# A change to a kernel

A Trainium2 kernel in raw Bass. Each change is traced through the code before it is run; then its result is given, and at the end why.

## The inputs

The reference program's inputs, by name, type and shape:

~~~text
x: float32 [64, 256, 256]
ctx_768: float32 [64, 77, 192]
L0_xattn_Wq: float32 [256, 512]
L0_xattn_Wk: float32 [192, 512]
L0_xattn_Wv: float32 [192, 512]
L0_xattn_Wo: float32 [512, 256]
L0_xattn_bo: float32 [256]
L0_ffn_sim_matrix: float32 [256, 16]
L0_ffn_gates: float32 [16]
L0_ffn_q_proj: float32 [16, 256, 64]
L0_ffn_k_proj: float32 [16, 256, 64]
L0_ffn_v_proj: float32 [16, 256, 64]
L0_ffn_o_proj: float32 [16, 64, 256]
~~~

## The kernel

This version passes the check below. Parts that the changes do not touch are left out, as marked.

~~~python
import concourse.bass as bass
from concourse import mybir
from concourse.alu_op_type import AluOpType as ALU
from contextlib import ExitStack
F32 = mybir.dt.float32
F32R = mybir.dt.float32r
U32 = mybir.dt.uint32
ACT = mybir.ActivationFunctionType
AX = mybir.AxisListType
def xattn_moe_kernel(nc, x, ctx_in, Wq, Wk, Wv, Wo, bo, sim_matrix, gates, q_proj, k_proj, v_proj, o_proj, out, rw_dram):
    B, T, C = x.shape
    NC, DC = ctx_in.shape[1:]
    P = 128
    NT = T // P
    CC = C // P
    INNER = Wq.shape[1]
    D = 64
    H = INNER // D
    HC = INNER // P
    GB = 3
    GROUPS = (B + GB - 1) // GB
    KEYS = GB * NC
    KP = KEYS + KEYS % 2
    TK = KP // 2
    HN = H * NC
    PC = (HN + P - 1) // P
    REST = HN - (PC - 1) * P
    E = sim_matrix.shape[1]
    QKV = 3 * D
    EP = E // 2
# ... lines 31 to 37 left out
    A_BANKS = 3
# ... lines 39 to 51 left out
    B_XT, B_QKV = 0, 2
    B_FILLS, B_BANKS = B_QKV + NT * EP, 3
    C_QK, C_S, C_PT, C_PV = 0, 1, 2, 3
# ... lines 55 to 65 left out
    def at(per_batch, n, which):
        return per_batch * n + which + 1
# ... lines 68 to 109 left out
    with es:
        def sb(name, shape, dt=F32):
            return es.enter_context(nc.sbuf_tensor(name, shape, dt))
        def split(name, shape):
            return sb(name + "_hi", shape, F32R), sb(name + "_lo", shape, F32R)
        def sem(name):
            return es.enter_context(nc.semaphore(name))
# ... lines 117 to 135 left out
        x2_tiles = [x2_first, *[late_tiles[:, k * NT * C:(k + 1) * NT * C].rearrange("p (t c) -> p t c", t=NT) for k in range(2)]]
# ... lines 137 to 147 left out
        both = sb("both", [P, 2, 2, KP], F32R)
        only = sb("only", [P, 2, 2, KP], F32R)
        draft = sb("draft", [P, 2, 4 * C], F32R)
        gq = sb("gq", [P, HC, CC, 2, 2 * NC], F32R)
        uo = sb("uo", [P, PC, 2, C], F32R)
        s_max = sb("s_max", [P, 2 * NT, HB])
        pT_hi = sb("pT_hi", [P, PC * T], F32R)
        pT_lo = sb("pT_lo", [P, PC * T], F32R)
        pT = [w_[:, :].rearrange("p (a b) -> p a b", a=PC) for w_ in (pT_hi, pT_lo)]
        p_sum = sb("p_sum", [P, 2, 2, NT, HB])
        x2T = split("x2T", [P, CC, T])
        rw_all = sb("rw_all", [P, EP, T])
# ... lines 160 to 174 left out
        q_rows = sb("q_rows", [P, T], F32R)
        m2 = sb("m2", [P, NT])
        p2_sum = sb("p2_sum", [P, 2, NT])
        mix = sb("mix", [P, EP, T])
        mixs = split("mixs", [P, EP, T])
        y = mix[:, EP - NT:EP, :]
        rwT = mix[0:E, 0, :]
# ... lines 182 to 191 stand in the diff
        banks_a = [es.enter_context(nc.psum_tensor(f"bank_a{k}", [P, 512], F32)) for k in range(A_BANKS)]
        banks_b = [es.enter_context(nc.psum_tensor(f"bank_b{k}", [P, 512], F32)) for k in range(B_BANKS)]
        banks_c = [es.enter_context(nc.psum_tensor(f"bank_c{k}", [P, 512], F32)) for k in range(2)]
        def bank_a(slot):
            return banks_a[A_ORDER.index(slot) % A_BANKS]
        def first_bank(kind, f):
            return banks_a[OPENING.index((kind, f)) % A_BANKS]
# ... lines 199 to 206 left out
        def bank_pt(n, k):
            return bank_a(f"PT{k}") if n else first_bank("pT", k)
        def bank_b(fill):
# ... lines 210 to 216 stand in the diff
        y_fill, y_evac = sem("y_fill"), sem("y_evac")
        ct_fill, ct_hi, ct_evac = sem("ct_fill"), sem("ct_hi"), sem("ct_evac")
        kv_fill, kv_hi, kv_evac = sem("kv_fill"), sem("kv_hi"), sem("kv_evac")
        g_fill, g_hi, g_evac = sem("g_fill"), sem("g_hi"), sem("g_evac")
        u_fill, u_hi, u_evac = sem("u_fill"), sem("u_hi"), sem("u_evac")
        g_in, u_in = sem("g_in"), sem("u_in")
        draft_out = [sem(f"draft_out{k}") for k in range(4)]
        first_out = [sem(f"first_out{k}") for k in range(FIRST_Dblock)]
        wq_fill, wq_hi = sem("wq_fill"), sem("wq_hi")
        b_fill, b_hi, b_evac = sem("b_fill"), sem("b_hi"), sem("b_evac")
        rT_fill, y2_fill, y2_evac = sem("rT_fill"), sem("y2_fill"), sem("y2_evac")
        c_fill, c_hi, c_evac = sem("c_fill"), sem("c_hi"), sem("c_evac")
        x_in, ct_in, y_out = sem("x_in"), sem("ct_in"), sem("y_out")
        ln_stats = [sem(f"ln_stats{k}") for k in (1, 2)]
        ln_var = [sem(f"ln_var{k}") for k in (1, 2)]
        ln_pow = [sem(f"ln_pow{k}") for k in (1, 2)]
        ln_done = [sem(f"ln_done{k}") for k in (1, 2)]
        rn_step = sem("rn_step")
        xb_ready = sem("xb_ready")
        s_max_ready, p_exp, p_sum_ready, p_ready = sem("s_max_ready"), sem("p_exp"), sem("p_sum_ready"), sem("p_ready")
        top_ready, idx_ready = sem("top_ready"), sem("idx_ready")
        pool_step = sem("pool_step")
        g_ready, e_ready, w_ready, w_sum_ready = sem("g_ready"), sem("e_ready"), sem("w_ready"), sem("w_sum_ready")
# ... lines 240 to 246 stand in the diff
        pad_done = sem("pad_done")
        uo_rows = [sem(f"uo_rows{k}") for k in range(HB)]
        acc_opened = sem("acc_opened")
        ln_shift = [sem(f"ln_shift{k}") for k in (1, 2)]
        passed = sem("passed")
# ... lines 252 to 257 left out
        u_dram = nc.dram_tensor("u_dram", (GROUPS, GB, HN, 2 * C), F32, kind="Internal").ap()
        def apart(eng):
            eng.sem_inc(passed, 1)
        SP_COLS = EP * T // 2
        stage = [*[mix[:, k * EP // 2:(k + 1) * EP // 2, :].rearrange("p a b -> p (a b)") for k in range(2)],
# ... lines 263 to 265 left out
        def proj_piece(ep):
            cols = slice(E + 2 * ep * QKV, E + 2 * (ep + 1) * QKV)
            loads = [(lambda s, k=k: s[:, 0:2 * QKV * CC].rearrange("p (k e x) -> p k e x", k=3, e=2)[:, k, :, :],
                      w_[2 * ep:2 * ep + 2, :, :].rearrange("e (p a) d -> p e (a d)", a=CC))
                     for k, w_ in enumerate((q_proj, k_proj, v_proj))]
# ... lines 271 to 273 left out
        def output_piece(k):
            heads = slice(k * HB, (k + 1) * HB)
            hi = wo[:, heads, :].rearrange("p a b -> p (a b)")
            return ([(lambda s, r=r: s[r * D:(r + 1) * D, 0:HB * C].rearrange("p (h c) -> p h c", h=HB),
                      Wo.rearrange("(h d) c -> d h c", h=H)[:, heads, :]) for r in range(2)],
                    [(hi, lambda s: s[:, 0:HB * C])],
                    [(hi[rows, e * C:(e + 1) * C], hi[rows, e * C:(e + 1) * C], lambda s, rows=rows, e=e: s[rows, e * C:(e + 1) * C])
                     for e in range(HB) for rows in [slice(D, P) if e % 2 == 0 else slice(0, D)]])
        def chunked_piece(dst, src, n):
            cols = n * src.shape[2]
            hi, lo = [t.rearrange("p a b -> p (a b)") for t in dst]
            return ([(lambda s: s[:, 0:cols].rearrange("p (a b) -> p a b", a=n), src)], [(hi, lambda s: s[:, 0:cols])],
                    [(lo, hi, lambda s: s[:, 0:cols])])
        def context_piece(dst, src):
            hi, lo = dst
# ... lines 289 to 313 left out
        def _(sp):
            def load_x(n):
                if n:
                    sp.wait_ge(xb_ready, at(1, n - 1, 0))
                    sp.wait_ge(ln_done[0], at(NT, n - 1, NT - 1))
                sp.dma_start(xt[:, :, :], x[n, :, :].rearrange("(t p) c -> p t c", p=P)).then_inc(x_in, 16)
            def load_ctx(gm):
                if gm:
                    sp.wait_ge(ct_fill, at(1, gm - 1, 0))
                rows = ctx_in[GB * gm:min(GB * gm + GB, B), :, :].rearrange("b k d -> (b k) d")
                for k in range(2):
                    keys = slice(k * TK, min((k + 1) * TK, rows.shape[0]))
                    count = keys.stop - keys.start
                    if count > 0:
                        sp.dma_start(ct[0:count, k, 0:DC], rows[keys, :]).then_inc(ct_in, 16)
                        sp.dma_start(ct[0:count, k, DC:2 * P], rows[keys, P:DC]).then_inc(ct_in, 16)
            def store_g(gm, f):
                sp.wait_ge(g_evac, at(H, gm, f))
# ... lines 332 to 336 left out
            def store_u(gm, f):
                hc, slot, at_k = f // 2, (H + f) % FIRST_Dblock, DRAFT[SLOT["u", f]]
                src, out_sem = (dblock[at_k], draft_out[at_k]) if gm else (first_dblock[slot], first_out[slot])
                sp.wait_ge(u_evac, at(H, gm, f))
                for b, k0, k1, row in u_rows(f):
                    if gm or b:
                        sp.dma_start(u_dram[gm, b, :, :].rearrange("(h k) x -> k h x", h=H)[k0:k1, 2 * hc:2 * hc + 2, :],
                                     src[row:row + k1 - k0, :].bitcast(F32).rearrange("p (h x) -> p h x", h=2)
                                     ).then_inc(out_sem, 16)
            def first_u(f):
                sp.wait_ge(u_evac, at(H, 0, f))
                for e, row, chunk, p0, count in first_rows(f):
                    sp.dma_start(uo[p0:p0 + count, chunk, :, :].rearrange("p l c -> p (l c)").bitcast(F32),
                                 first_dblock[(H + f) % FIRST_Dblock][row:row + count, e * 2 * C:(e + 1) * 2 * C].bitcast(F32)
                                 ).then_inc(uo_rows[f // 2], 16)
            def load_g(n):
                gm, b = n // GB, n % GB
                if gm:
                    for k in range(4):
                        if stored(k, step_of(gm, "g", H - 1), SLOT["g", H - 1], True):
                            sp.wait_ge(draft_out[k], stored(k, step_of(gm, "g", H - 1), SLOT["g", H - 1], True))
                else:
                    for k in range(FIRST_Dblock):
                        sp.wait_ge(first_out[k], first_stored(H)[k])
                sp.wait_ge(s_fill, at(2 * NT, n - 1, 3))
                sp.dma_start(gq[:, :, :, :, :].rearrange("p a b c d -> p (a b c d)").bitcast(F32), g_dram[gm, b, :, :]).then_inc(g_in, 16)
            def load_u(n):
                gm, b = n // GB, n % GB
                if gm:
                    for k in range(4):
                        sp.wait_ge(draft_out[k], stored(k, step_of(gm, "u", H - 1), SLOT["u", H - 1], True))
                else:
                    for k in range(FIRST_Dblock):
                        sp.wait_ge(first_out[k], first_stored(2 * H)[k])
                sp.wait_ge(y_fill, at(1, n - 1, 0))
                full = (PC - 1) * P
                sp.dma_start(uo[:, 0:PC - 1, :, :].rearrange("p a b c -> p a (b c)").bitcast(F32),
                             u_dram[gm, b, 0:full, :].rearrange("(a p) x -> p a x", p=P)).then_inc(u_in, 16)
# ... lines 375 to 382 stand in the diff
                    held = [p for p in range(k) if STAGE[p] == STAGE[k]]
                    if held:
                        sp.wait_ge(wt_ready, held[-1] + 1)
                    elif STAGE[k] >= 3:
                        sp.wait_ge(wq_twice, 2 * CC)
                    for view, src in PIECES[k][0]:
                        sp.dma_start(view(stage[STAGE[k]]), src).then_inc(wt_in[STAGE[k]], 16)
            load_weights(range(0, 1))
            load_x(0)
            sp.dma_start(wq_rows[:, :, :], Wq.rearrange("(a p) i -> p a i", p=P)).then_inc(wq_in, 16)
# ... lines 393 to 395 left out
            sp.dma_start(sim_raw[:, :, :], sim_matrix.rearrange("(p a) e -> p a e", a=CC)).then_inc(small_in, 16)
            sp.dma_start(sig[:, :], gates.partition_broadcast(P)).then_inc(small_in, 16)
            sp.dma_start(bo_all[:, :], bo.partition_broadcast(P)).then_inc(small_in, 16)
# ... lines 399 to 433 left out
            for kind, f in (("rows", 0), ("u", 0), ("u", 1), ("rows", 2), ("u", 2), ("u", 3), ("rows", 4), ("rows", 6), ("u", 4), ("u", 5),
                            ("u", 6), ("u", 7)):
                if kind == "rows":
# ... lines 437 to 456 left out
            load_u(2)
            load_x(3)
            turn(0, "L1")
# ... lines 460 to 466 stand in the diff
                nc.tensor.matmul(dst, lhs[1], rhs[0], start=start, stop=False)
                nc.tensor.matmul(dst, lhs[0], rhs[1], start=False, stop=False)
                return nc.tensor.matmul(dst, lhs[0], rhs[0], start=False, stop=stop)
            def part(pair, *at_):
                return [t[at_] for t in pair]
            def freed(slot, i):
                for back in range(A_BANKS, 3 * len(A_ORDER), A_BANKS):
# ... lines 474 to 478 left out
                    elif held == "Y":
                        if on(at_step + 1) and at_step >= 0:
                            return pe.wait_ge(y_evac, at(1, at_step + 1, 0))
# ... lines 482 to 490 left out
            def first_taken(kind, f):
                if kind == "xT":
                    pe.wait_ge(xt_evac, at(1, f, 0))
                elif kind == "y":
                    pe.wait_ge(y_evac, at(1, 0, 0))
                elif kind == "s":
                    pe.wait_ge(p_exp, at(2 * NT, f // (2 * NT), f % (2 * NT)))
                elif kind == "pT":
# ... lines 499 to 545 left out
            def j_k(gm, hc):
# ... lines 547 to 549 left out
                context_product(bank_job(gm, "k", hc)[:, keys], wk, slice(hc * P, (hc + 1) * P), keys).then_inc(kv_fill, 1)
            def j_v(gm, hc):
                weights(gm, W_V)
                keys = slice(0, KP)
                context_product(bank_job(gm, "v", hc)[:, keys], wv, slice(hc * P, (hc + 1) * P), keys).then_inc(kv_fill, 1)
            def j_g(gm, f):
# ... lines 556 to 559 left out
                for e in range(2):
                    dst, w_ = bank_job(gm, "g", f)[:, e * KP:e * KP + keys.stop], wq[:, 2 * hc + e, cc * P:(cc + 1) * P]
# ... lines 562 to 564 left out
            def j_u(gm, f):
# ... lines 566 to 569 left out
                for e in range(2):
                    dst, w_ = bank_job(gm, "u", f)[0:keys.stop - keys.start, e * C:(e + 1) * C], wo[:, 2 * hc + e, :]
# ... lines 572 to 574 left out
            def a_s(n, j):
                half, t = j // 2, j % 2
# ... lines 577 to 587 left out
            def a_pT(n, k):
                if k == 0:
                    pe.wait_ge(p_ready, at(2, n, 1))
                for t, chunk in ([(0, c) for c in range(PC - 1)], [(t, PC - 1) for t in range(NT)], [(1, c) for c in range(PC - 1)])[k]:
                    rows, col = (REST, t) if chunk == PC - 1 else (P, chunk)
# ... lines 593 to 595 left out
            def a_y(n, t):
# ... lines 597 to 605 left out
                for chunk in range(PC):
                    rows = slice(0, REST if chunk == PC - 1 else P)
                    last = product(bank_a("Y")[:, t * C:(t + 1) * C],
                                   [w_[rows, chunk, t * P:(t + 1) * P] for w_ in pT],
                                   [uo[rows, chunk, k, :] for k in range(2)], chunk == 0, chunk == PC - 1)
                if t == NT - 1:
                    last.then_inc(y_fill, 1)
            def query_weights():
                pe.wait_ge(wq_twice, 2 * CC)
                for k in range(HB):
                    for e in range(2):
                        for cc in range(CC):
                            last = nc.tensor.transpose((banks_b[1:3] + banks_c)[k][:, e * C + cc * P:e * C + (cc + 1) * P],
# ... lines 619 to 627 left out
            def b_qkv(n, j):
                fill, ep, t = B_QKV + j, j // NT, j % NT
                ring_b(n, fill)
                weights(n, W_QKV + ep)
                if ep == 0:
# ... lines 633 to 635 left out
                lo = 0 if ep == 0 else E + 2 * ep * QKV
                cols = slice(lo, E + 2 * (ep + 1) * QKV)
                for cc in range(CC):
                    last = product(bank_b(fill)[:, 0:cols.stop - lo], part(x2T, slice(None), cc, slice(t * P, (t + 1) * P)),
                                   part(wqkv, slice(None), cc, cols), cc == 0, cc == CC - 1)
# ... lines 641 to 647 stand in the diff
                last.then_inc(c_fill, 1)
            def c_s(n):
                pe.wait_ge(rwT_ready, at(1, n, 0))
# ... lines 651 to 658 stand in the diff
                pe.wait_ge(p2_ready, at(NT, n, NT - 1))
                for k in range(3):
                    last = nc.tensor.transpose(bank_c(C_PT)[:, k * P:(k + 1) * P], p2[:, k * P:(k + 1) * P], ident[:, :])
                last.then_inc(c_fill, 1)
            def c_rT(n):
# ... lines 664 to 667 left out
                for t in range(NT):
                    last = nc.tensor.transpose(bank_rT[0:E, t * P:(t + 1) * P], rw[:, t, :], ident[:, :])
                last.then_inc(rT_fill, 1)
            def c_pv(n):
# ... lines 672 to 692 stand in the diff
                for cc in range(CC):
                    last = nc.tensor.matmul(bank_b(0)[:, 0:E], ones[:, :], sim_sq[:, cc, :], start=cc == 0, stop=cc == CC - 1)
                last.then_inc(sim_norm, 1)
            pe.wait_ge(consts, 4)
            for k, (kind, f) in enumerate(OPENING):
# ... lines 698 to 717 left out
                elif kind == "pT":
# ... lines 719 to 736 left out
            def step(i):
                nxt, ahead, now, before, earlier = i + 2, i + 1, i, i - 1, i - 2
                def do(n, fn, *k):
                    if on(n):
                        fn(n, *k)
                def fill(slot, n, fn, *k):
                    if on(n):
                        freed(slot, i)
                        fn(n, *k)
                do(before, b_qkv, 6)
# ... lines 747 to 765 stand in the diff
                fill("PT1", ahead, a_pT, 1)
                do(before, b_qkv, 13)
                fill("PT2", ahead, a_pT, 2)
# ... lines 769 to 771 left out
                do(now, b_xT, 0)
                do(now, b_xT, 1)
                turn(i, "M1")
# ... lines 775 to 785 stand in the diff
                turn(i, "L1")
                do(now, b_qkv, 3)
                do(before, c_pv)
# ... lines 789 to 826 left out
        def _(act):
            copy = ACT.Copy
# ... lines 829 to 838 left out
            def a_xT(n):
                act.wait_ge(xt_fill, at(1, n, 0))
                nc.scalar.activation(xT[0][:, :, :].rearrange("p a b -> p (a b)"), bank_xt(n)[:, :], copy).then_inc(xt_hi, 1)
            keys = slice(0, KEYS)
            def j_ct(gm):
# ... lines 844 to 849 left out
                nc.scalar.activation(cT[1][D:P, 1, keys], src[D:P, 1, keys], copy).then_inc(ct_hi, 1)
            def stacks(src, k, cols):
# ... lines 852 to 854 left out
                nc.scalar.activation(both[0:D, k, 1, cols], src[D:P, cols], copy).then_inc(kv_hi, 1)
# ... lines 856 to 871 left out
            def draft_free(gm, kind, f):
# ... lines 873 to 881 left out
                if at_k >= 2 and on(i - 2):
                    act.wait_ge(y2_fill, at(1, i - 2, 0))
                return dblock[at_k]
            def j_g(gm, f):
# ... lines 886 to 892 left out
                nc.scalar.activation(dst[:, 0], src.rearrange("p h (b k) -> p h b k", b=GB), copy).then_inc(g_hi, 1)
            def first_g(f):
# ... lines 895 to 900 left out
                nc.scalar.activation(dst[:, 0, :, 1:GB], src[:, :, NC:KEYS].rearrange("p h (b k) -> p h b k", b=GB - 1), copy).then_inc(g_hi, 1)
            def j_u(gm, f):
# ... lines 903 to 912 left out
                nc.scalar.activation(dst[:, 0], bank_job(gm, "u", f)[0:TK, :].rearrange("p (h c) -> p h c", h=2), copy).then_inc(u_hi, 1)
            def a_exp(n, j):
                half, t = j // 2, j % 2
# ... lines 916 to 921 left out
            def a_pT(n, k):
                act.wait_ge(pt_fill, at(3, n, k))
                if k == 1:
                    nc.scalar.activation(pT[0][0:REST, PC - 1, :], bank_pt(n, 1)[0:REST, 0:T], copy).then_inc(pt_hi, 1)
                else:
                    t = k // 2
                    nc.scalar.activation(pT[0][:, 0:PC - 1, t * P:(t + 1) * P],
                                         bank_pt(n, k)[:, :].rearrange("p (a b) -> p a b", a=PC - 1), copy).then_inc(pt_hi, 1)
            def b_xT(n, t):
                act.wait_ge(b_fill, b_at(n, B_XT + t))
                nc.scalar.activation(x2T[0][:, :, t * P:(t + 1) * P], bank_b(B_XT + t)[:, 0:CC * P].rearrange("p (a b) -> p a b", a=CC),
                                     copy).then_inc(b_hi, 1)
# ... lines 934 to 936 left out
            def b_first(n, t):
# ... lines 938 to 943 left out
                for e in range(2):
                    last = nc.scalar.activation(acc[:, t, e, :], bank_b(B_QKV + t)[:, E + e * QKV:E + (e + 1) * QKV], copy,
# ... lines 946 to 957 left out
            def ln2_b(n):
# ... lines 959 to 962 left out
                if n > 1:
                    act.wait_ge(mix_lo, at(4, n - 2, 1))
                ln_b(1, n, x2_tiles[n % 3], x2n)
            def c_part(n, fill, dst, src):
                act.wait_ge(c_fill, c_at(n, fill))
                nc.scalar.activation(dst, src, copy).then_inc(c_hi, 1)
            def c_qk(n):
# ... lines 970 to 978 stand in the diff
                    act.wait_ge(c_evac, c_read(n, C_S) - NT + 1 + t)
# ... lines 980 to 989 stand in the diff
                    act.wait_ge(mix_lo, at(4, n - 1, 0))
                nc.scalar.activation(rwT[:, :], bank_rT[0:E, 0:T], copy).then_inc(rwT_ready, 1)
                act.wait_ge(rwT_ready, at(1, n, 0))
                nc.scalar.dma_start(rw_dram[:, :], rwT[:, :]).then_inc(rwT_out, 16)
            def c_rw(n):
                act.wait_ge(rwT_out, 16 * (n + 1))
                if n:
                    act.wait_ge(mix_ready, at(4, n - 1, 3))
                else:
                    act.wait_ge(wt_ready, len(PIECES))
                for k in range(2):
                    nc.scalar.dma_start(rw_all[k * D:(k + 1) * D, :, :],
                                        rw_dram[:, :].rearrange("(a k) t -> k a t", k=2)[k].partition_broadcast(D)).then_inc(rw_all_in, 16)
            def c_pv(n):
# ... lines 1004 to 1009 stand in the diff
                if kind == "ct":
                    j_ct(f)
                    if f == 0:
# ... lines 1013 to 1028 left out
                elif kind == "pT":
# ... lines 1030 to 1050 left out
            def step(i):
                nxt, ahead, now, before, earlier = i + 2, i + 1, i, i - 1, i - 2
                def do(n, fn, *k):
                    if on(n):
                        fn(n, *k)
# ... lines 1056 to 1126 left out
        def _(dve):
# ... lines 1128 to 1168 left out
            def ln2_a(n):
                dve.wait_ge(y_evac, at(1, n, 0))
# ... lines 1171 to 1181 left out
            def flat(pair, *at_):
                return [t[at_].rearrange("p a b -> p (a b)") for t in pair]
            def a_xT(n):
                hi, lo = flat(xT, slice(None), slice(None), slice(None))
                dve.wait_ge(xt_hi, at(1, n, 0))
                V.tensor_tensor(lo, bank_xt(n)[:, :], hi.bitcast(F32), ALU.subtract).then_inc(xt_evac, 1)
# ... lines 1188 to 1205 left out
            def first_g(f):
                src = bank_job(0, "g", f)[:, 0:2 * KP].rearrange("p (h x) -> p h x", h=2)
                hi, lo = [gq[:, f // 2, f % 2, k, :].rearrange("p (h k) -> p h k", h=2) for k in range(2)]
                V.tensor_tensor(lo, src[:, :, 0:NC], hi.bitcast(F32), ALU.subtract)
                dst = first_dblock[f % FIRST_Dblock][:, 0:GB * 4 * NC].rearrange("p (b l h k) -> p l h b k", b=GB, l=2, h=2)
                V.tensor_tensor(dst[:, 1, :, 1:GB], src[:, :, NC:KEYS].rearrange("p h (b k) -> p h b k", b=GB - 1),
                                dst[:, 0, :, 1:GB].bitcast(F32), ALU.subtract).then_inc(g_evac, 1)
            def j_g(gm, f):
# ... lines 1214 to 1219 left out
                V.tensor_tensor(dst[:, 1], src.rearrange("p h (b k) -> p h b k", b=GB), dst[:, 0].bitcast(F32),
                                ALU.subtract).then_inc(g_evac, 1)
            def j_u(gm, f):
                dve.wait_ge(u_hi, at(H, gm, f))
                dst = (dblock[DRAFT[SLOT["u", f]]] if gm else first_dblock[(H + f) % FIRST_Dblock])[0:TK, :].rearrange("p (h l c) -> p l h c", h=2, l=2)
                V.tensor_tensor(dst[:, 1], bank_job(gm, "u", f)[0:TK, :].rearrange("p (h c) -> p h c", h=2), dst[:, 0].bitcast(F32),
                                ALU.subtract).then_inc(u_evac, 1)
# ... lines 1227 to 1230 left out
            def a_psum(n, half):
                dve.wait_ge(p_exp, at(2 * NT, n, 2 * half + 1))
                if n:
                    dve.wait_ge(p_ready, at(2, n - 1, half))
                V.reciprocal(p_sum[:, half, 1, :, :], p_sum[:, half, 0, :, :]).then_inc(p_sum_ready, 1)
            def a_pT(n, k):
                dve.wait_ge(pt_hi, at(3, n, k))
                if k == 1:
                    V.tensor_tensor(pT[1][0:REST, PC - 1, :], bank_pt(n, 1)[0:REST, 0:T], pT[0][0:REST, PC - 1, :].bitcast(F32),
                                    ALU.subtract).then_inc(pt_evac, 1)
                else:
                    cols = slice(k // 2 * P, (k // 2 + 1) * P)
                    V.tensor_tensor(pT[1][:, 0:PC - 1, cols], bank_pt(n, k)[:, :].rearrange("p (a b) -> p a b", a=PC - 1),
                                    pT[0][:, 0:PC - 1, cols].bitcast(F32), ALU.subtract).then_inc(pt_evac, 1)
            def a_y(n):
                dve.wait_ge(y_fill, at(1, n, 0))
                dve.wait_ge(xb_ready, at(1, n, 0))
                V.tensor_tensor(x2_tiles[n % 3][:, :, :].rearrange("p a b -> p (a b)"), bank_a("Y")[:, :],
                                xb[:, :, :].rearrange("p a b -> p (a b)"), ALU.add).then_inc(y_evac, 1)
            def b_xT(n, t):
                dve.wait_ge(b_hi, at(NT, n, t))
                V.tensor_tensor(x2T[1][:, :, t * P:(t + 1) * P], bank_b(B_XT + t)[:, 0:CC * P].rearrange("p (a b) -> p a b", a=CC),
                                x2T[0].bitcast(F32)[:, :, t * P:(t + 1) * P], ALU.subtract).then_inc(b_evac, 1)
            def b_z(n, t):
# ... lines 1255 to 1257 left out
                V.scalar_tensor_tensor(z[:, t, :], bank_b(B_QKV + t)[:, 0:E], rn[:, 2, t:t + 1], sig[:, :],
                                       ALU.mult, ALU.subtract).then_inc(top_ready, 1)
# ... lines 1260 to 1271 left out
            def b_wsum(n):
                dve.wait_ge(w_ready, at(1, n, 0))
                V.tensor_reduce(w_sum[:, 0, :], w[:, :, :], AX.X, ALU.add).then_inc(w_sum_ready, 1)
                dve.wait_ge(w_sum_ready, at(2, n, 0))
                V.reciprocal(w_sum[:, 1, :], w_sum[:, 0, :]).then_inc(w_sum_ready, 1)
            def b_qkv(n, j):
                fill, ep, t = B_QKV + j, j // NT, j % NT
                dve.wait_ge(b_fill, b_at(n, fill))
                for k in range(2):
                    e = 2 * ep + k
                    src = bank_b(fill)[:, k * QKV:(k + 1) * QKV]
                    if ep == 1:
# ... lines 1284 to 1286 left out
                    V.scalar_tensor_tensor(acc[:, t, k, :], src, rw[:, t, e:e + 1], acc[:, t, k, :],
                                           ALU.mult, ALU.add).then_inc(b_evac, 1)
            def c_part(n, fill, which, pair, src):
                dve.wait_ge(c_hi, at(2, n, which))
# ... lines 1291 to 1297 stand in the diff
                dve.wait_ge(c_fill, c_at(n, C_S))
                apart(dve)
                for t in range(NT):
                    keys = slice(t * P, t * P + (t + 1) * P)
                    V.tensor_tensor_reduce(out=p2[:, keys], in0=bank_c(C_S)[:, keys], in1=causal[:, T - (t + 1) * P:T],
# ... lines 1303 to 1309 stand in the diff
                dve.wait_ge(p2_sum_ready, at(1, n, 0))
                for t in range(NT):
                    keys = slice(t * P, t * P + (t + 1) * P)
                    V.tensor_scalar(p2[:, keys], p2[:, keys], p2_sum[:, 1, t:t + 1], None, ALU.mult).then_inc(p2_ready, 1)
            def c_mix(n, j):
# ... lines 1315 to 1327 stand in the diff
                    if kind == "ct":
                        j_ct(gm)
                    elif kind == "k":
# ... lines 1331 to 1337 left out
            def step(i):
                nxt, ahead, now, before, earlier = i + 2, i + 1, i, i - 1, i - 2
                def do(n, fn, *k):
                    if on(n):
                        fn(n, *k)
# ... lines 1343 to 1355 left out
                do(nxt, ln1_a)
                do(now, b_norm, 1)
                do(ahead, a_psum, 1)
# ... lines 1359 to 1365 stand in the diff
                do(ahead, a_pT, 1)
                do(before, b_qkv, 13)
                do(ahead, a_pT, 2)
# ... lines 1369 to 1376 left out
                do(before, c_qk)
                do(now, b_z, 1)
                do(now, b_top)
# ... lines 1380 to 1385 stand in the diff
                turn(i, "M3")
                do(before, c_pT)
                do(now, b_qkv, 2)
                do(now, b_qkv, 3)
                do(before, c_mix, 0)
                do(before, c_mix, 1)
# ... lines 1392 to 1398 stand in the diff
                dve.wait_ge(small_in, 48)
                V.tensor_tensor(sim_sq[:, :, :], sim_raw[:, :, :], sim_raw[:, :, :], ALU.mult).then_inc(sim_step, 1)
            def sim_sums():
                dve.wait_ge(sim_norm, 1)
                V.tensor_copy(sim_n[:, :], bank_b(0)[:, 0:E]).then_inc(sim_norm, 1)
            def sim_gates():
# ... lines 1405 to 1414 left out
                V.tensor_tensor(wsim[1][:, :, :], sim_sq[:, :, :], wsim[0].bitcast(F32)[:, :, :], ALU.subtract).then_inc(sim_step, 1)
                dve.wait_ge(sig_step, 1)
                V.tensor_scalar(half_e[:, :], half_e[:, :], 1.0, None, ALU.add).then_inc(sig_step, 1)
# ... lines 1418 to 1503 left out
        def _(pool):
            G = nc.gpsimd
            CHAIN = 9
            G.memset(ident[:, :], 0.0).then_inc(pool_step, 1)
            G.memset(causal[:, :], 0.0).then_inc(pool_step, 1)
            G.iota(iota_i[:, :], pattern=[[1, E]], base=0, channel_multiplier=0).then_inc(pool_step, 1)
# ... lines 1510 to 1512 left out
            G.affine_select(out=causal[:, :], in_=causal[:, :], compare_op=ALU.is_ge, fill=MASKED, base=P,
                            pattern=[[-1, T]], channel_multiplier=1).then_inc(pool_step, 1)
            G.tensor_copy(iota[:, :], iota_i[:, :]).then_inc(pool_step, 1)
# ... lines 1516 to 1525 left out
            def power(n, k):
# ... lines 1527 to 1534 left out
                G.tensor_tensor(dst, src, expo[:, 0:m], ALU.pow).then_inc(ln_pow[k], 1)
                pool.wait_ge(ln_pow[k], at(1, n, 0))
                G.tensor_tensor(shift[k][:, :], minus[k][:, :], pow_out[k][:, 0, :], ALU.mult).then_inc(ln_shift[k], 1)
            def a_xb(n):
# ... lines 1539 to 1541 left out
                else:
                    pool.wait_ge(y_evac, at(1, n - 1, 0))
                G.tensor_tensor(xb[:, :, :], xt[:, :, :], bo_all[:, :].unsqueeze(1).to_broadcast([P, NT, C]),
                                ALU.add).then_inc(xb_ready, 1)
            def b_route_1(n):
                pool.wait_ge(top_ready, at(4, n, 3))
                apart(pool)
                G.tensor_scalar(z_top[:, :], top[:, :, 0], 0.0, None, ALU.max).then_inc(pool_step, 1)
                G.tensor_scalar(g[:, :, :], z[:, :, :], 0.0, None, ALU.max).then_inc(pool_step, 1)
                G.tensor_scalar(busy[:, :], top[:, :, 0], 0.0, 2.0 * E, ALU.is_gt, ALU.mult).then_inc(pool_step, 1)
                G.tensor_scalar(act_on[:, :, :], z[:, :, :], 0.0, None, ALU.is_gt).then_inc(pool_step, 1)
                pool.wait_ge(pool_step, chain(n, 1))
                G.tensor_tensor(g[:, :, :], g[:, :, :], z_top[:, :].unsqueeze(2).to_broadcast([P, NT, E]),
                                ALU.subtract).then_inc(g_ready, 1)
                pool.wait_ge(pool_step, chain(n, 2))
                G.tensor_tensor(wanted[:, :, :], iota[:, :].unsqueeze(1).to_broadcast([P, NT, E]),
                                busy[:, :].unsqueeze(2).to_broadcast([P, NT, E]), ALU.subtract).then_inc(pool_step, 1)
            def b_route_2(n):
                pool.wait_ge(idx_ready, at(3, n, 2))
                pool.wait_ge(pool_step, chain(n, 4))
                G.tensor_tensor(off[:, :, :, :], wanted[:, :, :].unsqueeze(2).to_broadcast([P, NT, 2, E]),
                                idxf[:, :, 0:2].unsqueeze(3).to_broadcast([P, NT, 2, E]), ALU.subtract).then_inc(pool_step, 1)
                pool.wait_ge(pool_step, chain(n, 5))
                G.tensor_scalar(picks[:, :, :, :], off[:, :, :, :], 0.0, None, ALU.is_equal).then_inc(pool_step, 1)
                for k in range(2):
                    pool.wait_ge(pool_step, chain(n, 6 + k))
                    G.tensor_tensor(act_on[:, :, :], act_on[:, :, :], picks[:, :, k, :], ALU.add).then_inc(pool_step, 1)
            def b_w(n):
                pool.wait_ge(pool_step, chain(n, 8))
                pool.wait_ge(e_ready, at(1, n, 0))
                G.tensor_tensor(w[:, :, :], w[:, :, :], act_on[:, :, :], ALU.mult).then_inc(w_ready, 1)
            def b_rw(n):
# ... lines 1574 to 1576 left out
                G.tensor_tensor(rw[:, :, :], w[:, :, :], w_sum[:, 1, :].unsqueeze(2).to_broadcast([P, NT, E]),
                                ALU.mult).then_inc(rw_ready, 1)
            def b_sum(n, t):
                pool.wait_ge(b_evac, b_read(n, B_QKV + NT * (EP - 1) + t))
                if n:
                    pool.wait_ge(v2_ready, at(2, n - 1, 1))
                    pool.wait_ge(c_fill, c_at(n - 1, C_QK))
                pool.wait_ge(rwT_out, 16 * (n + 1))
# ... lines 1585 to 1597 stand in the diff
                G.tensor_tensor(part, part, p_sum[:, half, 1, :, :].unsqueeze(3).to_broadcast([P, NT, HB, NC]),
                                ALU.mult).then_inc(p_ready, 1)
            def c_mix(n, j):
                if j == 2:
                    pool.wait_ge(draft_out[3], stored(3, n + 1, "E3", True))
                pool.wait_ge(mix_hi, at(4, n, j))
                G.tensor_tensor(mixs[1][:, 2 * j:2 * j + 2, :], mix[:, 2 * j:2 * j + 2, :],
                                mixs[0].bitcast(F32)[:, 2 * j:2 * j + 2, :], ALU.subtract).then_inc(mix_lo, 1)
            def step(i):
                nxt, ahead, now, before, earlier = i + 2, i + 1, i, i - 1, i - 2
# ... lines 1608 to 1614 stand in the diff
                do(ahead, a_p, 1)
                do(nxt, power, 0)
                do(before, b_sum, 0)
                do(before, b_sum, 1)
# ... lines 1619 to 1627 left out
            G.tensor_tensor(sim_n[:, :], sim_n[:, :], expo[:, NT:NT + 1].to_broadcast([P, E]), ALU.pow).then_inc(sim_norm, 1)
# ... lines 1629 to 1641 left out
            for i in range(1, B + 2):
# ... lines 1643 to 1663 left out
~~~

## The check

Each version is built for the chip and then run in the instruction-level simulator with its race detector on. The run must end, and the outputs must be finite and agree with the reference within bounds. A version can fail by a data race, a semaphore race, a deadlock, NaN or inf, wrong values, a read of memory that it has not written, or a refusal by the build. The simulator fills memory that was never written with NaN and refuses most reads of bytes that still belong to an earlier tile.

## Change 1, to the kernel above

~~~diff
--- before.py
+++ after.py
@@ -182,10 +182,11 @@
         qkv = mix[:, 0:2, :].rearrange("p a b -> p (a b)")[:, 0:NT * QKV].rearrange("p (t f) -> p t f", t=NT)
         x2n = mix[:, 2:2 + NT, :]
         p2 = mix[:, 4:6, :].rearrange("p a b -> p (a b)")[:, 0:3 * P]
-        k_hi, q_stack, k_stack = [mixs[0][:, k, :] for k in range(3)]
-        v2 = [mixs[0][:, 4 + k, :].rearrange("p (t a d) -> p t a d", t=NT, a=2) for k in range(2)]
-        p2T = [mixs[1][:, 2 * k:2 * k + 2, :].rearrange("p a b -> p (a b)")[:, 0:3 * P].rearrange("p (a b) -> p a b", a=3)
-               for k in range(2)]
+        k_hi, q_stack, k_stack = [(*[mixs[0][:, k, :]] * (B - 1), pT[0][:, k, :]) for k in range(3)]
+        v2 = [[rows.rearrange("p (t a d) -> p t a d", t=NT, a=2) for rows in (*[mixs[0][:, 4 + k, :]] * (B - 1), pT[1][:, k, :])]
+              for k in range(2)]
+        p2T = [[rows.rearrange("p a b -> p (a b)")[:, 0:3 * P].rearrange("p (a b) -> p a b", a=3)
+                for rows in (*[mixs[1][:, 2 * k:2 * k + 2, :]] * (B - 1), pT[k][:, 3 - k:5 - k, :])] for k in range(2)]
         first_dblock = [draft[:, 0, :], draft[:, 1, :], *[mixs[k][:, j * EP // 2:(j + 1) * EP // 2, :].rearrange("p a b -> p (a b)")
                                                           for k in range(2) for j in range(2)]]
         dblock = [first_dblock[k] for k in FIRST_USE]
@@ -210,7 +211,11 @@
             return banks_b[fill % B_BANKS]
         def bank_c(fill):
             return banks_c[{C_QK: 1, C_S: 0, C_PT: 1, C_PV: 0}[fill]]
-        bank_rT, bank_y2 = banks_c[0], banks_c[1]
+        bank_rT = banks_c[0]
+        def bank_y2(n):
+            return banks_a[0] if n == B - 2 else banks_c[1]
+        def y_tile(n):
+            return x2_tiles[n % 3] if n == B - 2 else y
         xt_fill, xt_hi, xt_evac = sem("xt_fill"), sem("xt_hi"), sem("xt_evac")
         s_fill = sem("s_fill")
         pt_fill, pt_hi, pt_evac = sem("pt_fill"), sem("pt_hi"), sem("pt_evac")
@@ -240,7 +245,7 @@
         rw_ready, qkv_ready, v2_ready = sem("rw_ready"), sem("qkv_ready"), sem("v2_ready")
         rwT_ready, rwT_out, rw_all_in, aT2_ready = sem("rwT_ready"), sem("rwT_out"), sem("rw_all_in"), sem("aT2_ready")
         p2_exp, p2_sum_ready, p2_ready = sem("p2_exp"), sem("p2_sum_ready"), sem("p2_ready")
-        mix_ready, mix_hi, mix_lo = sem("mix_ready"), sem("mix_hi"), sem("mix_lo")
+        mix_ready, mix_hi, mix_lo, last_lo = sem("mix_ready"), sem("mix_hi"), sem("mix_lo"), sem("last_lo")
         wq_in, wq_twice = sem("wq_in"), sem("wq_twice")
         consts, wt_in, wt_hi, wt_ready = sem("consts"), [sem(f"wt_in{k}") for k in range(5)], sem("wt_hi"), sem("wt_ready")
         small_in, sig_step, sim_step, sim_norm = sem("small_in"), sem("sig_step"), sem("sim_step"), sem("sim_norm")
@@ -375,8 +380,13 @@
                 sp.dma_start(uo[0:REST, PC - 1, :, :].rearrange("p b c -> p (b c)").bitcast(F32),
                              u_dram[gm, b, full:HN, :]).then_inc(u_in, 16)
             def store(n):
-                sp.wait_ge(y2_evac, at(1, n, 0))
-                sp.dma_start(out[n, :, :].rearrange("(t p) c -> p t c", p=P), y[:, :, :]).then_inc(y_out, 16)
+                if n < B - 1:
+                    sp.wait_ge(y2_evac, at(1, n, 0))
+                    sp.dma_start(out[n, :, :].rearrange("(t p) c -> p t c", p=P), y_tile(n)[:, :, :]).then_inc(y_out, 16)
+                    return
+                for t in range(NT):
+                    sp.wait_ge(y2_evac, at(1, n, t))
+                    sp.dma_start(out[n, t * P:(t + 1) * P, :], y[:, t, :]).then_inc(y_out, 16)
             load_ctx(0)
             def load_weights(pieces):
                 for k in pieces:
@@ -460,7 +470,7 @@
             turn(0, "L2")
             for i in range(1, B + 2):
                 step(i)
-            sp.wait_ge(y_out, 16 * B)
+            sp.wait_ge(y_out, 16 * (B - 1 + NT))
         @block.tensor
         def _(pe):
             def product(dst, lhs, rhs, start=True, stop=True):
@@ -641,7 +651,7 @@
                 last.then_inc(b_fill, 1)
             def c_qk(n):
                 if n:
-                    pe.wait_ge(y2_evac, at(1, n - 1, 0))
+                    pe.wait_ge(y2_evac, at(1, n - 1 if n < B - 1 else n - 2, 0))
                 pe.wait_ge(qkv_ready, at(NT, n, NT - 1))
                 for t in range(NT):
                     last = nc.tensor.transpose(bank_c(C_QK)[:, t * P:(t + 1) * P], qkv[:, t, 0:2 * D], ident[:, :])
@@ -651,8 +661,8 @@
                 pe.wait_ge(c_evac, c_read(n, C_QK))
                 for t in range(NT):
                     keys, dst = (t + 1) * P, bank_c(C_S)[:, t * P:t * P + (t + 1) * P]
-                    nc.tensor.matmul(dst, q_stack[:, t * P:(t + 1) * P], k_stack[:, 0:keys], start=True, stop=False)
-                    last = nc.tensor.matmul(dst, q_rows[:, t * P:(t + 1) * P], k_stack[:, 0:keys], start=False, stop=True)
+                    nc.tensor.matmul(dst, q_stack[n][:, t * P:(t + 1) * P], k_stack[n][:, 0:keys], start=True, stop=False)
+                    last = nc.tensor.matmul(dst, q_rows[:, t * P:(t + 1) * P], k_stack[n][:, 0:keys], start=False, stop=True)
                 last.then_inc(c_fill, 1)
             def c_pT(n):
                 pe.wait_ge(c_evac, c_read(n, C_QK))
@@ -672,21 +682,26 @@
                 pe.wait_ge(c_evac, c_read(n, C_S))
                 pe.wait_ge(c_evac, c_read(n, C_PT))
                 pe.wait_ge(v2_ready, at(2, n, 1))
-                vs = [[w_[:, t, :, :].rearrange("p a b -> p (a b)") for w_ in v2] for t in range(NT)]
-                product(bank_c(C_PV)[:, 0:T], vs[0], [w_[:, 0:2, :].rearrange("p a b -> p (a b)") for w_ in p2T], True, False)
-                product(bank_c(C_PV)[:, P:T], vs[1], part(p2T, slice(None), 2, slice(None)), False, True).then_inc(c_fill, 1)
+                vs = [[w_[n][:, t, :, :].rearrange("p a b -> p (a b)") for w_ in v2] for t in range(NT)]
+                product(bank_c(C_PV)[:, 0:T], vs[0], [w_[n][:, 0:2, :].rearrange("p a b -> p (a b)") for w_ in p2T], True, False)
+                product(bank_c(C_PV)[:, P:T], vs[1], [w_[n][:, 2, :] for w_ in p2T], False, True).then_inc(c_fill, 1)
             def c_y(n, quarter):
                 t, half = quarter // 2, quarter % 2
                 if quarter == 0:
                     pe.wait_ge(c_evac, c_read(n, C_PT))
+                    if n == B - 2:
+                        pe.wait_ge(y_evac, at(1, B - 1, 0))
                     weights(n, W_O2)
                 for ep in range(half * EP // 2, (half + 1) * EP // 2):
                     if t == 0 and ep % 2 == 0:
-                        pe.wait_ge(mix_lo, at(4, n, ep // 2))
-                    last = product(bank_y2[:, t * C:(t + 1) * C],
+                        if n < B - 1:
+                            pe.wait_ge(mix_lo, at(4, n, ep // 2))
+                        else:
+                            pe.wait_ge((mix_lo, last_lo)[ep // 2 % 2], ep // 4 + 1 + (4 * n if ep // 2 % 2 == 0 else 0))
+                    last = product(bank_y2(n)[:, t * C:(t + 1) * C],
                                    part(mixs, slice(None), ep, slice(t * P, (t + 1) * P)),
                                    part(wo2, slice(None), ep, slice(None)), ep == 0, ep == EP - 1)
-                if quarter == 3:
+                if quarter == 3 or n == B - 1 and half == 1:
                     last.then_inc(y2_fill, 1)
             def sim_norms():
                 pe.wait_ge(sim_step, 1)
@@ -747,19 +762,23 @@
                 turn(i, "E0")
                 do(before, c_rT)
                 do(before, b_qkv, 7)
-                do(earlier, c_y, 0)
+                if i != B:
+                    do(earlier, c_y, 0)
                 fill("S0", ahead, a_s, 0)
                 do(before, b_qkv, 8)
                 fill("S1", ahead, a_s, 1)
-                do(earlier, c_y, 1)
+                if i != B:
+                    do(earlier, c_y, 1)
                 do(before, b_qkv, 9)
                 fill("S2", ahead, a_s, 2)
                 do(before, b_qkv, 10)
                 fill("S3", ahead, a_s, 3)
-                do(earlier, c_y, 2)
+                if i != B:
+                    do(earlier, c_y, 2)
                 do(before, b_qkv, 11)
                 turn(i, "E1")
-                do(earlier, c_y, 3)
+                if i != B:
+                    do(earlier, c_y, 3)
                 turn(i, "E2")
                 do(before, b_qkv, 12)
                 fill("PT0", ahead, a_pT, 0)
@@ -775,11 +794,17 @@
                 fill("XT", nxt, a_xT)
                 turn(i, "M2")
                 do(before, c_qk)
+                if i == B:
+                    c_y(B - 2, 0)
+                    c_y(B - 2, 1)
                 do(now, b_qkv, 0)
                 do(now, b_qkv, 1)
                 turn(i, "M3")
                 do(now, b_qkv, 2)
                 do(before, c_s)
+                if i == B:
+                    c_y(B - 2, 2)
+                    c_y(B - 2, 3)
                 fill("Y", ahead, a_y, 0)
                 do(ahead, a_y, 1)
                 do(before, c_pT)
@@ -970,9 +995,9 @@
                 src = bank_c(C_QK)[:, 0:T]
                 act.wait_ge(c_fill, c_at(n, C_QK))
                 nc.scalar.activation(q_rows[0:D, :], src[0:D, :], copy)
-                nc.scalar.activation(k_hi[D:P, :], src[D:P, :], copy)
-                nc.scalar.activation(q_stack[D:P, :], src[0:D, :], copy)
-                nc.scalar.activation(k_stack[0:D, :], src[D:P, :], copy).then_inc(c_hi, 1)
+                nc.scalar.activation(k_hi[n][D:P, :], src[D:P, :], copy)
+                nc.scalar.activation(q_stack[n][D:P, :], src[0:D, :], copy)
+                nc.scalar.activation(k_stack[n][0:D, :], src[D:P, :], copy).then_inc(c_hi, 1)
             def c_exp(n):
                 for t in range(NT):
                     keys = slice(t * P, t * P + (t + 1) * P)
@@ -980,10 +1005,10 @@
                     nc.scalar.activation(p2[:, keys], p2[:, keys], ACT.Exp, bias=m2[:, t:t + 1], scale=-1.0,
                                          accum_out=p2_sum[:, 0, t:t + 1]).then_inc(p2_exp, 1)
             def c_pT(n):
-                if n:
+                if 0 < n < B - 1:
                     act.wait_ge(y2_fill, at(1, n - 1, 0))
                 act.wait_ge(draft_out[2], stored(2, n + 1, "E2", True))
-                c_part(n, C_PT, p2T[0][:, :, :].rearrange("p a b -> p (a b)"), bank_c(C_PT)[:, 0:3 * P])
+                c_part(n, C_PT, p2T[0][n][:, :, :].rearrange("p a b -> p (a b)"), bank_c(C_PT)[:, 0:3 * P])
             def c_rT(n):
                 act.wait_ge(rT_fill, at(1, n, 0))
                 if n:
@@ -1004,6 +1029,8 @@
                 act.wait_ge(c_fill, c_at(n, C_PV))
                 nc.scalar.activation(aT2[:, :], bank_c(C_PV)[:, 0:T], copy).then_inc(aT2_ready, 1)
             def c_mix(n, j):
+                if n == B - 1 and j == 0:
+                    act.wait_ge(y2_fill, at(1, n - 1, 0))
                 act.wait_ge(mix_ready, at(4, n, j))
                 nc.scalar.activation(mixs[0][:, 2 * j:2 * j + 2, :], mix[:, 2 * j:2 * j + 2, :], copy).then_inc(mix_hi, 1)
             for kind, f in OPENING:
@@ -1291,7 +1318,7 @@
                 V.tensor_tensor(pair[1], src, pair[0].bitcast(F32), ALU.subtract).then_inc(c_evac, 1)
             def c_qk(n):
                 dve.wait_ge(c_hi, at(2, n, 0))
-                for stack, hi, rows in ((q_stack, q_rows, slice(0, D)), (k_stack, k_hi, slice(D, P))):
+                for stack, hi, rows in ((q_stack[n], q_rows, slice(0, D)), (k_stack[n], k_hi[n], slice(D, P))):
                     last = V.tensor_tensor(stack[rows, :], bank_c(C_QK)[rows, 0:T], hi.bitcast(F32)[rows, :], ALU.subtract)
                 last.then_inc(c_evac, 1)
             def c_s(n):
@@ -1303,7 +1330,7 @@
                                            scale=-SCALE, scalar=BIG, op0=ALU.add, op1=ALU.min,
                                            accum_out=m2[:, t:t + 1]).then_inc(c_evac, 1)
             def c_pT(n):
-                c_part(n, C_PT, 1, flat(p2T, slice(None), slice(None), slice(None)), bank_c(C_PT)[:, 0:3 * P])
+                c_part(n, C_PT, 1, [w_[n][:, :, :].rearrange("p a b -> p (a b)") for w_ in p2T], bank_c(C_PT)[:, 0:3 * P])
             def c_p(n):
                 dve.wait_ge(p2_exp, at(NT, n, NT - 1))
                 V.reciprocal(p2_sum[:, 1, :], p2_sum[:, 0, :]).then_inc(p2_sum_ready, 1)
@@ -1315,13 +1342,22 @@
                 dve.wait_ge(rw_all_in, 32 * (n + 1))
                 dve.wait_ge(aT2_ready, at(1, n, 0))
                 if j == 3 and n:
-                    dve.wait_ge(y_out, 16 * n)
+                    dve.wait_ge(y_out, 16 * (n if n < B - 1 else n - 1))
                 V.tensor_tensor(mix[:, 2 * j:2 * j + 2, :], rw_all[:, 2 * j:2 * j + 2, :],
                                 aT2[:, :].unsqueeze(1).to_broadcast([P, 2, T]), ALU.mult).then_inc(mix_ready, 1)
             def c_y(n):
-                dve.wait_ge(y2_fill, at(1, n, 0))
-                V.tensor_tensor(y[:, :, :].rearrange("p a b -> p (a b)"), bank_y2[:, :],
-                                x2_tiles[n % 3][:, :, :].rearrange("p a b -> p (a b)"), ALU.add).then_inc(y2_evac, 1)
+                if n < B - 1:
+                    dve.wait_ge(y2_fill, at(1, n, 0))
+                    V.tensor_tensor(y_tile(n)[:, :, :].rearrange("p a b -> p (a b)"), bank_y2(n)[:, :],
+                                    x2_tiles[n % 3][:, :, :].rearrange("p a b -> p (a b)"), ALU.add).then_inc(y2_evac, 1)
+                    return
+                for t in range(NT):
+                    dve.wait_ge(y2_fill, at(1, n, t))
+                    V.tensor_tensor(y[:, t, :], bank_y2(n)[:, t * C:(t + 1) * C], x2_tiles[n % 3][:, t, :], ALU.add).then_inc(y2_evac, 1)
+            def last_mix_lo(j):
+                dve.wait_ge(mix_hi, at(4, B - 1, j))
+                V.tensor_tensor(mixs[1][:, 2 * j:2 * j + 2, :], mix[:, 2 * j:2 * j + 2, :],
+                                mixs[0].bitcast(F32)[:, 2 * j:2 * j + 2, :], ALU.subtract).then_inc(last_lo, 1)
             def turn(i, slot):
                 if job(i, slot):
                     gm, kind, f = job(i, slot)
@@ -1359,7 +1395,8 @@
                 do(now, b_norm, 2)
                 do(before, b_qkv, 11)
                 turn(i, "E1")
-                do(earlier, c_y)
+                if i != B:
+                    do(earlier, c_y)
                 do(before, b_qkv, 12)
                 turn(i, "E2")
                 do(ahead, a_pT, 0)
@@ -1380,6 +1417,8 @@
                 do(now, b_index)
                 do(before, c_s)
                 do(before, c_p)
+                if i == B:
+                    c_y(B - 2)
                 do(now, b_wsum)
                 turn(i, "M2")
                 do(ahead, a_y)
@@ -1392,7 +1431,11 @@
                 turn(i, "L1")
                 do(now, b_qkv, 4)
                 do(before, c_mix, 2)
+                if i == B:
+                    last_mix_lo(1)
                 do(before, c_mix, 3)
+                if i == B:
+                    last_mix_lo(3)
                 do(now, b_qkv, 5)
                 turn(i, "L2")
             def sim_squares():
@@ -1585,13 +1628,15 @@
                 G.tensor_tensor(qkv[:, t, :], acc[:, t, 0, :], acc[:, t, 1, :], ALU.add).then_inc(qkv_ready, 1)
             def c_v(n):
                 pool.wait_ge(qkv_ready, at(NT, n, NT - 1))
-                if n:
+                if n == B - 1:
+                    pool.wait_ge(y_fill, at(1, n, 0))
+                elif n:
                     pool.wait_ge(y2_fill, at(1, n - 1, 0))
                 apart(pool)
                 v_in = qkv[:, :, 2 * D:QKV].unsqueeze(2).to_broadcast([P, NT, 2, D])
-                G.tensor_copy(v2[0][:, :, :, :], v_in).then_inc(v2_ready, 1)
+                G.tensor_copy(v2[0][n][:, :, :, :], v_in).then_inc(v2_ready, 1)
                 pool.wait_ge(v2_ready, at(2, n, 0))
-                G.tensor_tensor(v2[1][:, :, :, :], v_in, v2[0].bitcast(F32)[:, :, :, :], ALU.subtract).then_inc(v2_ready, 1)
+                G.tensor_tensor(v2[1][n][:, :, :, :], v_in, v2[0][n].bitcast(F32)[:, :, :, :], ALU.subtract).then_inc(v2_ready, 1)
             def a_p(n, half):
                 pool.wait_ge(p_sum_ready, at(2, n, half))
                 part = probs[:, :, half * HB * NC:(half + 1) * HB * NC].rearrange("p t (h k) -> p t h k", h=HB)
@@ -1608,7 +1653,7 @@
                 def do(n, fn, *k):
                     if on(n):
                         fn(n, *k)
-                for j in range(4):
+                for j in range(0, 4, 2 if earlier == B - 1 else 1):
                     do(earlier, c_mix, j)
                 do(now, power, 1)
                 do(ahead, a_p, 0)
~~~

### Trace

1. The hunks, in order.
- 182: for n = B-1, `k_hi`, `q_stack`, `k_stack`, `v2` and `p2T` move from `mixs` to planes of `pT`.
- 210: `bank_y2(n)` is `banks_a[0]` for B-2, else `banks_c[1]`; `y_tile(B-2)` is an x2 tile.
- 240: new semaphore `last_lo`.
- 375 and 460: store of B-1 is split by t; the final `y_out` count changes.
- 641, 651, 672: PE `c_qk` waits on an older `y2_evac`; operands are indexed by n.
- 672, `c_y`: a `y_evac` wait, the `mix_lo`/`last_lo` choice, and an extra `y2_fill` for B-1.
- 747 and 775: at i = B, `c_y(B-2)` moves after `c_qk` and `c_s`.
- 970 to 1004: ACT operands are indexed; the `y2_fill` wait of B-1 moves from `c_pT` to `c_mix(.,0)`.
- 1291 to 1392: DVE operands are indexed; the `y_out` threshold, `c_y` split by t, `last_mix_lo`, and the placement change.
- 1585 and 1608: Pool `c_v` waits on `y_fill` for B-1; Pool does only j = 0, 2 of the last mix.

2. Shapes. `"Y"` fills `bank_a` with `t * C` columns, and the add covers all 512, so NT*C = 512. The reshape of a 512-wide PT bank to `a=PC - 1` with P = 128 columns gives PC = 5. Since `mix` is reshaped to NT*QKV = 192*NT within two planes of T, T = 256 fits (NT = 2, C = 256). `pT[0]` then holds planes 0, 1, 2 for the stacks and 3:5 for `p2T[0]`. `pT[1]` holds planes 0, 1 for `v2` and 2:4 for `p2T[1]`. All planes are below 5, disjoint, and F32R like `mixs`. Legal.

3. Are the `pT` planes free when batch B-1 writes them? Their last reader is `a_y(B-1)`, run at i = B-2. ACT `c_qk(B-1)` follows `c_fill` of a transpose that PE issues at i = B; the Trainium skill's TensorE page says matmuls complete in program order. Pool is not behind that fill, but `pool.wait_ge(y_fill, at(1, n, 0))` covers it. The DVE `p2T` write follows `c_hi`. Closed.

4. Are the new planes written before being read? PE `c_s` reads `q_stack[n]` and `k_stack[n]` in full: ACT writes rows D:P of `q_stack` and 0:D of `k_stack`, DVE the other halves, and PE waits on `c_evac`. `p2T[k][n]` comes from ACT and DVE over all 3*P columns; `v2` comes from Pool and is guarded by `v2_ready`. Closed.

5. Is `banks_a[0]` free for `c_y(B-2)`? `pe.wait_ge(y_evac, at(1, B-1, 0))` waits for B, the last Y evacuation. That Y depends on the PT evacuations and, through p, on the S reads of the same batch. At i = B no `fill` slot with `ahead` or `nxt` is on. Jobs feed batches up to B-1, whose attention is already finished. Parts of the job schedule are left out, but their products are needed before a_s(B-1) and a_y(B-1). Nothing printed refills the bank.

6. Is `banks_c[1]` free for `c_qk(B-1)`? Its last y2 user is B-3. The wait becomes `y2_evac` at (1, B-3, 0) = B-2, which is that evacuation. Closed.

7. Is `mixs` overwritten while the delayed `c_y(B-2)` reads it? ACT `c_mix(B-1, 0)` waits on `y2_fill` = B-1, raised on the last product of quarter 3. Pool and DVE lo writes follow `mix_hi`. `last_mix_lo(3)` has no `draft_out[3]` wait of its own. Pool made one for B-2 at j = 2, and the chain `mix_lo`, PE, `y2_fill`, ACT, `mix_hi` carries it to DVE. Closed.

8. Lo counts with n = B-1: Pool raises `mix_lo` to 4n+1 (j=0) and 4n+2 (j=2). PE asks at ep = 0 for 0+1+4n and at ep = 4 for 1+1+4n. `last_lo` reaches 1 and 2; PE asks for 1 at ep = 2 and 2 at ep = 6. They agree.

9. Does the DVE in-place add hurt? `c_y(B-2)` writes `x2_tiles[(B-2) % 3]` at the same indices it reads, with one PSUM input. No later `a_y` reuses the tile, and the store follows `y2_evac`. Fine.

10. `y_out`: `c_mix(B-1, 3)` waits for 16*(B-2). The same value was already awaited in `c_mix(B-2, 3)`, earlier on DVE than the evacuation that lets store(B-2) issue. So store B-2 cannot meet it ambiguously. The total is (B-1) + NT DMAs of 16, matching the final wait.

11. Does the delayed order close a cycle? At i = B PE runs `c_qk(B-1)`, `c_y(B-2,0..1)`, `c_s`, `c_y(B-2,2..3)`. `mix_lo(B-2)` comes from Pool at the start of its step, from mixes DVE made at i = B-1. DVE runs `c_s`, `c_p`, then `c_y(B-2)`; `c_p` needs only `p2_exp` from ACT. `last_mix_lo(1)` needs `mix_hi` of j = 1, whose `mix_ready` precedes it, and `last_mix_lo(3)` likewise follows `c_mix(.,3)`. ACT's step order is left out, so this closes only as far as the printed lines go.

12. The split of the last `c_y`. For n = B-1, `bank_y2` is `banks_c[1]` for both t. `if quarter == 3 or n == B - 1 and half == 1` raises `y2_fill` to B after quarter 1, when only columns 0:256 are done. DVE then passes `dve.wait_ge(y2_fill, at(1, n, 0))` = B and reads `bank_y2(n)[:, 0:256]`. Does anything hold PE back from quarter 2? At i = B+1 the `fill` calls for S2 and S3 are off, and so are `before` b_qkv. Inside `c_y`, the waits sit under `quarter == 0` and `t == 0`, and quarter 2 has t = 1. PE goes straight on to write columns 256:512 of the same 2 KiB bank on all 128 partitions: EP products of three matmuls each.

13. Disjoint columns do not save this. The Trainium skill's PSUM page says a TensorE write and a VectorE read of one bank and quadrant at once are a collision, disjoint columns included, and that guarding must be by bank × quadrant. The first `start=True` of t = 1 clears only written-bits, so the t = 0 sums would stay correct; the fault is the unordered bank access. Elsewhere the printed fills signal once the bank is complete: `a_y` increments only at `t == NT - 1`, and `c_rT`, `c_s` and the older `c_y` increment on the last product.

14. `y` itself is safe. DVE writes `y[:, 0, :]`, in `mix[:, EP-2:EP]`, after PE has seen `last_lo` = 2, so both ACT and DVE have read that plane. The t = 1 write is disjoint from the store of t = 0.

15. Weighing: the relocation into `pT`, the counts and the delayed B-2 block all hold. The remaining fault is the DVE read of the first half of `banks_c[1]` against PE's writes to its second half, unordered on every schedule and overlapping because the second half is long. The forecast is a PSUM bank conflict in the last batch's `c_y`. The doubt is whether the detector judges PSUM by bank or only by bytes.

Verdict before the run: it fails with a data race (chance of passing: 21 in 100).

### Result

The version failed with a data race.

~~~text
PsumBankConflict: PSUM bank conflict (core 0): DVE READ(bank_c1) and the earlier PE WRITE(bank_c1) both use PSUM bank 7, partitions 0-31, and nothing orders them: the earlier instruction is PE instruction #17300 and engine DVE is only synchronized with PE instructions through #17282.
Prior Instruction I-24127 :  PE Matmult out=[dt.float32@bank_c1_set+256:[[512, 128], [1, 256]]] in=[dt.float32r@wo2_hi_set+1280:[[2048, 128], [1, 256]], dt.float32r@mixs_hi_set+1408:[[2048, 128], [1, 128]]] start_tensor_calc=False stop_tensor_calc=False tile_size=(128, 128) tile_position=(0, 0) 
Current Instruction I-45150 : DVE TensorTensor wait:S[y2_fill]>=64 out=[dt.float32@mix_set+1536:[[2048, 128], [1, 256]]] in=[dt.float32@bank_c1_set:[[512, 128], [1, 256]], dt.float32@x2_first_set:[[512, 128], [1, 256]]] op=AluOpType.add  update:S[y2_evac]++1
~~~

## Trying a fix

Steps 12 and 13 found this. `y2_fill` >= 64 sets B = 64; the DVE READ is the t = 0 add of `bank_c1`, the PE WRITE at +256 is t = 1, ep = 5. The halves need separate banks; waiting for the whole bank would undo the split.

~~~diff
--- before.py
+++ after.py
@@ -213,6 +213,6 @@
             return banks_c[{C_QK: 1, C_S: 0, C_PT: 1, C_PV: 0}[fill]]
         bank_rT = banks_c[0]
-        def bank_y2(n):
-            return banks_a[0] if n == B - 2 else banks_c[1]
+        def bank_y2(n, t=0):
+            return banks_a[0] if n == B - 2 else banks_c[0 if n == B - 1 and t else 1]
         def y_tile(n):
             return x2_tiles[n % 3] if n == B - 2 else y
@@ -699,5 +699,5 @@
                         else:
                             pe.wait_ge((mix_lo, last_lo)[ep // 2 % 2], ep // 4 + 1 + (4 * n if ep // 2 % 2 == 0 else 0))
-                    last = product(bank_y2(n)[:, t * C:(t + 1) * C],
+                    last = product(bank_y2(n, t)[:, t * C:(t + 1) * C],
                                    part(mixs, slice(None), ep, slice(t * P, (t + 1) * P)),
                                    part(wo2, slice(None), ep, slice(None)), ep == 0, ep == EP - 1)
@@ -1354,5 +1354,5 @@
                 for t in range(NT):
                     dve.wait_ge(y2_fill, at(1, n, t))
-                    V.tensor_tensor(y[:, t, :], bank_y2(n)[:, t * C:(t + 1) * C], x2_tiles[n % 3][:, t, :], ALU.add).then_inc(y2_evac, 1)
+                    V.tensor_tensor(y[:, t, :], bank_y2(n, t)[:, t * C:(t + 1) * C], x2_tiles[n % 3][:, t, :], ALU.add).then_inc(y2_evac, 1)
             def last_mix_lo(j):
                 dve.wait_ge(mix_hi, at(4, B - 1, j))
~~~

The last t = 1 sums now go to `banks_c[0]`, and each half is read after its own `y2_fill`. That bank's last printed reader is ACT's `aT2` copy; `aT2_ready`, `mix_ready`, `mix_hi` and `mix_lo` carry its end to PE before quarter 0. No count or space changes, and `start=True` still opens the new half. The remaining risk is a fault in the final stores or their left-out order, hidden until now; it looks small. Chance of passing: 90 in 100.

The patched version passed the check.

The patched version passed, so the unordered bank access is gone in the simulator; it was not run on a chip. The patch cures the fault: each half has its own bank, and the order through `mix_lo` traced above was already there, so no wait is added. That no left-out line uses `banks_c[0]` unordered after the `aT2` copy rests on the run, not on the printed code. It gives up neither the early `y2_fill` nor the overlap. The run tested the three edits together, none alone, and the printed lines show no other place to mend.

## Why change 1 failed

The rule is that accesses of two engines to PSUM must be ordered by bank × quadrant, disjoint columns included; the message applies it to such columns, and the Trainium skill's PSUM page states it and reports that a collision on a chip ends with status 1004 and mostly wrong data for the reader. Before the change `c_y` signalled only at `quarter == 3`, after both halves, so the add never met a write of that `c_y` to its bank. A chip would meet that if the two accesses overlap in time.

The trace in hindsight. The forecast was right, and by the right cause: step 12 found the early signal and the absent wait, and step 13 applied the bank rule. The closing doubt of step 15, whether the detector judges by bank or only by bytes, is settled: by bank, since the reported columns are disjoint. The patched version keeps the relocation into `pT`, the split `mix_lo`/`last_lo` counts and the delayed `c_y(B-2)`, so the conclusions of steps 3 to 11 are borne out in the simulator. Step 5 rested on the job schedule and `A_ORDER`, step 7 on the values of `stored` and `FIRST_USE`, and step 11 on ACT's step order, all left out.

To carry over. When a change signals part of a PSUM bank early so that VectorE or ScalarE can drain it, check whether TensorE goes on writing other columns of that bank and quadrant with nothing to order the two; disjoint columns do not separate the engines.
